# A change to a kernel

A Trainium2 kernel in Tile for eight cores. Each change is traced through the code before it is run; then its result is given, and at the end why.

## The inputs

From the reference program:

~~~python
kernel_name = 'mk_conv_seq_d1_conv_nhwc256_79adce'
def setup_float32(seed: int = 0):
    np.random.seed(seed)
    _w = jnp.asarray
    def _rec_inputs():
        import jax
        import jax.numpy as jnp
        _gk = jax.random.key(0)
        x = -0.0002928 + 1 * jax.random.normal(jax.random.fold_in(_gk, 1), (4, 64, 64, 256), jnp.float32)
        return x
    x = _rec_inputs()
    def _L0_conv_setup():
        import jax, jax.numpy as jnp
        import numpy as np
        key = jax.random.key(0)
        ks = jax.random.split(key, 8)
        B, W, H, C = (4, 64, 64, 256)
        C2 = C // 2
        s = 0.05
        x = jax.random.normal(ks[0], (B, W, H, C), dtype=jnp.float32)
        Wq = jax.random.normal(ks[1], (C, C2), dtype=jnp.float32) * s
        bq = jax.random.normal(ks[2], (C2,), dtype=jnp.float32) * s
        Wk = jax.random.normal(ks[3], (C, C2), dtype=jnp.float32) * s
        bk = jax.random.normal(ks[4], (C2,), dtype=jnp.float32) * s
        Wv = jax.random.normal(ks[5], (C, C), dtype=jnp.float32) * s
        bv = jax.random.normal(ks[6], (C,), dtype=jnp.float32) * s
        gamma = jnp.array([0.5], dtype=jnp.float32)
        return {'x': x, 'Wq': Wq, 'bq': bq, 'Wk': Wk, 'bk': bk, 'Wv': Wv, 'bv': bv, 'gamma': gamma}
    _L0_conv_all = _L0_conv_setup()
    _L0_conv_in = {k: v for k, v in _L0_conv_all.items() if k in ('Wq', 'bq', 'Wk', 'bk', 'Wv', 'bv', 'gamma', )}
    del _L0_conv_all
    return {
        "x": x,
        "L0_conv_Wq": _L0_conv_in["Wq"],
        "L0_conv_bq": _L0_conv_in["bq"],
        "L0_conv_Wk": _L0_conv_in["Wk"],
        "L0_conv_bk": _L0_conv_in["bk"],
        "L0_conv_Wv": _L0_conv_in["Wv"],
        "L0_conv_bv": _L0_conv_in["bv"],
        "L0_conv_gamma": _L0_conv_in["gamma"],
    }
def setup_inputs():
    return {k: jnp.asarray(v).astype(jnp.bfloat16) for k, v in setup_float32(0).items()}
~~~

## The kernel

This version passes the check below.

~~~python
from contextlib import ExitStack
from concourse import bass, masks, mybir
from concourse import replica_groups as RG
from concourse.libnrt import PhysicalAddress
F32 = mybir.dt.float32
I32 = mybir.dt.int32
BF16 = mybir.dt.bfloat16
ACTF = mybir.ActivationFunctionType
ALU = mybir.AluOpType
AX = mybir.AxisListType
ET = mybir.EngineType
CHUNKS = [(0, 512), (512, 512), (1024, 512), (1536, 256), (1792, 256)]
NP = 19
SUMLAG = 2.75
SPREAD = 3
S_MIN = 2.0**-80
S_MAX = 2.0**100
def input_shard_spec():
    return {"x": (("core_a", "core_b"), None, None, None)}
def _peer(arm, r):
    base = arm.logical - arm.logical % 8
    me = RG.logical_to_physical_core_id(arm.logical, arm.node_id_4)
    to = RG.logical_to_physical_core_id(base + r, arm.node_id_4)
    pa = PhysicalAddress.from_phys(to)
    mask = RG.get_dma_mask_from_physical(me, to)
    return dict(pid=pa.pnc, routing_id=arm.pa.rid, dma_engine_mask=mask)
def _n_engines(arm, src, dst):
    base = arm.logical - arm.logical % 8
    a = RG.logical_to_physical_core_id(base + src, arm.node_id_4)
    b = RG.logical_to_physical_core_id(base + dst, arm.node_id_4)
    return bin(RG.get_dma_mask_from_physical(a, b)).count("1")
def kernel(tc, ins, outs):
    nc = tc.nc
    x, out = ins["x"], outs[0]
    xf = x[:, :, :, :].flatten()
    nch = len(CHUNKS)
    h_v = nc.vector.partition_id() % 2
    slot_v = [h_v, 1 - h_v]
    h_a = nc.scalar.partition_id() % 2
    slot_a = [h_a, 1 - h_a]
    with (
        tc.sbuf_pool(name="const", bufs=1) as cp,
        tc.sbuf_pool(name="work", bufs=1) as wp,
        ExitStack() as main,
    ):
        ones = cp.tile([128, 512], BF16, name="ones")
        nc.vector.memset(ones[:], 1.0)
        one1 = cp.tile([1, 1], F32, name="one1")
        nc.vector.memset(one1[:], 1.0)
        ident = cp.tile([128, 128], BF16, name="ident")
        so = cp.tile([128, 2, 16, 128], BF16, name="so")
        xT = cp.tile([128, 2, 8, 2, 128], BF16, name="xT")
        xsrc = xf.rearrange("(c g k j e) -> c g k j e", c=128, g=2, k=2, j=8)
        xr = cp.tile([128, 2, 2, 1024], BF16, name="xr")
        xrsrc = xf.rearrange("(c g a k e) -> c g a k e", c=128, g=2, a=2, k=2)
        wqk = cp.tile([128, 2, 256], BF16, name="wqk")
        wv = cp.tile([128, 2, 256], BF16, name="wv")
        bqk = cp.tile([128, 256], BF16, name="bqk")
        bvt = cp.tile([128, 2], BF16, name="bvt")
        gam = cp.tile([128, 1], BF16, name="gam")
        gbv = cp.tile([128, 2], F32, name="gbv")
        gamf = cp.tile([128, 1], F32, name="gamf")
        tiny = cp.tile([128, 1], F32, name="tiny")
        with tc.high_priority():
            nc.gpsimd.dma_start(out=gam[:], in_=ins["L0_conv_gamma"][:].partition_broadcast(128))
            nc.gpsimd.dma_start(
                out=bvt[:], in_=ins["L0_conv_bv"][:].rearrange("(k p) -> p k", p=128), allow_slow_non_contiguous=True
            )
            masks.make_identity(nc, ident[:])
            nc.gpsimd.memset(tiny[:], 1e-35)
            nc.gpsimd.dma_start(out=bqk[:, 0:128], in_=ins["L0_conv_bq"][:].partition_broadcast(128))
        sh = cp.tile([128, 1], F32, name="sh")
        tl = cp.tile([1, 1], F32, name="tl")
        xn = cp.tile([128, 128], BF16, name="xn")
        for arm in tc.SwitchCoreId([ET.SP], n=128):
            k = arm.logical % 2
            for g in range(2):
                for j0 in range(0, 8, 4):
                    nc.sync.dma_start_transpose(
                        out=xT[:, g, j0 : j0 + 4].rearrange("p j k c -> p (j k) c"),
                        in_=xsrc[:, g, k, j0 : j0 + 4, :].rearrange("c j e -> c (j e)"),
                    )
            nc.sync.dma_start_transpose(out=xn[:], in_=xrsrc[:, 1, 1, k, 896:1024])
        def load_w(dst, name):
            nc.scalar.dma_start(out=dst, in_=ins[name][:, :].rearrange("(k p) d -> p k d", p=128))
        load_w(wqk[:, :, 128:256], "L0_conv_Wk")
        nc.scalar.dma_start(out=bqk[:, 128:256], in_=ins["L0_conv_bk"][:].partition_broadcast(128))
        load_w(wqk[:, :, 0:128], "L0_conv_Wq")
        load_w(wv[:], "L0_conv_Wv")
        nc.scalar.activation(out=tl[:], in_=one1[:], func=ACTF.Exp)
        Q = cp.tile([128, 16, 128], BF16, name="Q")
        Ks = cp.tile([128, 128], BF16, name="Ks")
        Ko, Kr = [cp.tile([128, 2, 8, 128], BF16, name=f"K{o}") for o in "or"]
        Vo, Vr = [cp.tile([128, 2, 4, 2, 256], BF16, name=f"V{o}") for o in "or"]
        wl = CHUNKS[-1][1]
        units = [(ci, 0, 2, 0, CHUNKS[ci][1]) for ci in range(nch - 2)]
        units += [(nch - 2, g, 1, 0, CHUNKS[-2][1]) for g in range(2)]
        units += [(nch - 1, 0, 1, 0, wl)] + [(nch - 1, 1, 1, c, 64) for c in range(0, wl, 64)]
        parts = [[u[4]] for u in units]
        parts[-5] = [128, 64, 64]
        tail = len(units) - 6
        n_tail = sum(len(p) for p in parts[tail:])
        recv = [cp.tile([128, 8, gn, cw], BF16, name=f"recv{i}") for i, (_, _, gn, _, cw) in enumerate(units)]
        lim = cp.tile([128, 16], F32, name="lim")
        flag = cp.tile([128, 16], BF16, name="flag")
        fall = cp.tile([128, 8, 16], BF16, name="fall")
        fint = cp.tile([128, 1], I32, name="fint")
        def kt(rho):
            return (Kr if rho // 8 % 2 else Ko)[:, rho // 16, rho % 8, :]
        def vt(rho):
            return (Vr if rho // 16 else Vo)[:, rho // 8 % 2, rho % 8 // 2, rho % 2, :]
        Qf = Q[:].rearrange("c j d -> c (j d)")
        ov = ovs = out[:, :, :, :].rearrange("b w h c -> b (w h c)").rearrange(
            "b (c g a k n) -> c b k g a n", c=128, g=2, a=2, k=2
        )
        with tc.collective(
            replica_groups=[list(range(8))],
            shared_outs=[Kr[:], Vr[:], fall[:]] + [t[:] for t in recv],
            sems=4 + len(units),
        ) as cc, tc.manual_schedule(engines={ET.PE, ET.DVE, ET.Activation}):
            early_t, early_p = ExitStack(), ExitStack()
            tp = early_t.enter_context(tc.psum_pool(name="early_t", bufs=4))
            qp = early_p.enter_context(tc.psum_pool(name="early_p", bufs=4, side="right"))
            def ps_t(shape, dt=F32):
                return tp.tile(shape, dt, name="t", tag="t", bufs=4)
            def ps_p(shape, dt=F32):
                return qp.tile(shape, dt, name="q", tag="q", bufs=4)
            def ps_e(shape, dt=F32):
                return pe.tile(shape, dt, name="e", tag="e", bufs=2)
            def ps_a(shape, dt=F32):
                return pa.tile(shape, dt, name="a", tag="a", bufs=2)
            warm = ps_t([128, 512])
            for i in range(6):
                nc.tensor.matmul(warm[:], lhsT=ones[:, 0:128], rhs=ones[:], start=True, stop=True)
            bb = bqk[:].rearrange("c (a d) -> c a d", a=2)
            def proj(ps, g, js, c0, c1):
                for i, j in enumerate(js):
                    for k in range(2):
                        nc.tensor.matmul(
                            ps[:, i, :],
                            lhsT=xT[:, g, j, k, :],
                            rhs=wqk[:, k, c0:c1],
                            start=k == 0,
                            stop=k == 1,
                        )
            def kput(ps, g, j0, nj):
                nc.vector.tensor_tensor(
                    out=Ko[:, bass.ds(slot_v[g], 1), j0 : j0 + nj, :].rearrange("c o j d -> c (o j) d"),
                    in0=ps,
                    in1=bb[:, 1:2, :].to_broadcast([128, nj, 128]),
                    op=ALU.add,
                )
            def qput(ps, g, q):
                i0 = g * 8 + 4 * q
                nc.vector.tensor_tensor(
                    out=Q[:, i0 : i0 + 4, :], in0=ps, in1=bb[:, 0:1, :].to_broadcast([128, 4, 128]), op=ALU.add
                )
            def qproj(g, q):
                ps = ps_a([128, 4, 128])
                proj(ps, g, range(4 * q, 4 * q + 4), 0, 128)
                qput(ps[:], g, q)
            vput = []
            def vproj(jp, e, dve=False, alloc=ps_a):
                ps = alloc([128, 2, 256])
                for jj in range(2):
                    for k in range(2):
                        nc.tensor.matmul(
                            ps[:, jj, :],
                            lhsT=wv[:, k, e * 128 : (e + 1) * 128],
                            rhs=xT[:, :, 2 * jp + jj, k, :],
                            start=k == 0,
                            stop=k == 1,
                        )
                jl = 2 * jp % 4
                dst = Vo[:, bass.ds((slot_v if dve else slot_a)[jp // 2], 1), jl : jl + 2, e, :].rearrange(
                    "p o j c -> p (o j) c"
                )
                if dve:
                    put = nc.vector.tensor_scalar(
                        out=dst, in0=ps[:], scalar1=gamf[:, 0:1], scalar2=gbv[:, e : e + 1],
                        op0=ALU.mult, op1=ALU.add,
                    )
                    if jp == 1:
                        tc.declare_no_dep(put.ins, vput[-1].ins, reason="the other half of d', whatever the slot")
                else:
                    put = nc.scalar.activation(
                        out=dst, in_=ps[:], func=ACTF.Identity, bias=gbv[:, e : e + 1], scale=gamf[:, 0:1]
                    )
                vput.append(put)
            def send_k():
                for arm in tc.SwitchCoreId([ET.Pool], n=128):
                    r = arm.logical % 8
                    for i in range(2):
                        cc.remote_dma(Kr[:, i], Ko[:, 1 - i], remote_sem=cc.sems[0], **_peer(arm, r ^ 1))
                    cc.wait_inc(cc.sems[0], 2 * _n_engines(arm, r ^ 1, r), acquire=[Kr[:]])
            def send_v():
                for arm in tc.SwitchCoreId([ET.Pool], n=128):
                    r = arm.logical % 8
                    for i in range(2):
                        cc.remote_dma(Vr[:, i], Vo[:, 1 - i], remote_sem=cc.sems[1], **_peer(arm, r ^ 1))
                    for a in range(2):
                        nc.gpsimd.dma_start(out=xr[:, :, a, :], in_=xrsrc[:, :, a, r % 2, :])
                    cc.wait_inc(cc.sems[1], 2 * _n_engines(arm, r ^ 1, r), acquire=[Vr[:]])
            mx = wp.tile([128, 1], BF16, name="mx")
            m1 = wp.tile([1, 1], BF16, name="m1")
            nshift = cp.tile([128, 1], F32, name="nshift")
            def kproj(g, q):
                ps = ps_p([128, 4, 128])
                proj(ps, g, range(4 * q, 4 * q + 4), 128, 256)
                kput(ps[:], g, 4 * q, 4)
                return ps
            nc.scalar.copy(out=gamf[:], in_=gam[:])
            nc.scalar.activation(out=gbv[:], in_=bvt[:], func=ACTF.Copy, scale=gamf[:, 0:1])
            psk = kproj(0, 0)
            psq = ps_p([128, 4, 128])
            proj(psq, 0, range(4), 0, 128)
            nc.vector.tensor_tensor(out=Ks[:], in0=psk[:, 0, :], in1=bb[:, 1, :], op=ALU.add)
            qput(psq[:], 0, 0)
            kproj(0, 1)
            psq = ps_p([128, 4, 128])
            proj(psq, 0, range(4, 8), 0, 128)
            pse = ps_t([128, 256])
            nc.tensor.matmul(pse[:], lhsT=Ks[:], rhs=Qf[:, 0:256], start=True, stop=True)
            nc.vector.reduce_max(out=mx[:], in_=pse[:], axis=AX.X)
            qput(psq[:], 0, 1)
            v00 = ps_t([128, 2, 256])
            psk = ps_p([128, 4, 128])
            proj(psk, 1, range(4), 128, 256)
            kput(psk[:], 1, 0, 4)
            vproj(0, 0, alloc=lambda shape: v00)
            vproj(0, 1, alloc=ps_t)
            psm = ps_t([1, 128], BF16)
            nc.tensor.transpose(out=psm[:], in_=mx[:], identity=ident[:])
            nc.vector.reduce_max(out=m1[:], in_=psm[:], axis=AX.X)
            psk = ps_p([128, 4, 128])
            proj(psk, 1, range(4, 8), 128, 256)
            kput(psk[:], 1, 4, 4)
            send_k()
            psb = ps_t([128, 1])
            vproj(1, 0, alloc=ps_p)
            nc.tensor.matmul(psb[:], lhsT=ones[0:1, 0:128], rhs=m1[:], start=True, stop=True)
            nc.vector.tensor_scalar(out=sh[:], in0=psb[:], scalar1=-2.0, scalar2=80.0, op0=ALU.mult, op1=ALU.add)
            nc.vector.tensor_scalar(out=nshift[:], in0=psb[:], scalar1=-1.0, scalar2=16.0, op0=ALU.mult, op1=ALU.add)
            nc.vector.tensor_tensor(out=nshift[:], in0=nshift[:], in1=sh[:], op=ALU.min)
            vproj(1, 1, True, alloc=ps_p)
            early_t.close()
            pe = main.enter_context(tc.psum_pool(name="pe", bufs=2))
            fill = [
                lambda: None,
                lambda: (vproj(2, 0, True), qproj(1, 0)),
                lambda: vproj(2, 1, True),
                lambda: vproj(3, 0, True),
                lambda: (vproj(3, 1, True), send_v()),
                lambda: qproj(1, 1),
            ]
            steps = []
            for ci, (n0, w) in enumerate(CHUNKS):
                T = 1024 // w
                for t in range(0, 32, T):
                    steps.append((ci, n0, w, T, t))
            P, acc, acs, pair, rinv = {}, {}, {}, {}, {}
            sfin = {}
            todo = []
            def emit_e(i):
                ci, n0, w, T, t = steps[i]
                ps = ps_e([128, T, w])
                for u in range(T):
                    nc.tensor.matmul(ps[:, u, :], lhsT=kt(t + u), rhs=Qf[:, n0 : n0 + w], start=True, stop=True)
                p = wp.tile([128, T, w], BF16, name="p", tag="p", bufs=NP)
                nc.scalar.activation(out=p[:], in_=ps[:], func=ACTF.Exp, bias=nshift[:, 0:1], scale=1.0)
                P[i] = p
                if t // T % 2:
                    todo.append((i + (4 if i < 12 else 0), i))
            def fold(cur, m, w, dt):
                while m > 1:
                    m //= 2
                    nxt = wp.tile([128, m, w], dt, name="part", tag=f"part{m}{dt}", bufs=1)
                    nc.vector.tensor_tensor(out=nxt[:], in0=cur[:, 0:m, :], in1=cur[:, m : 2 * m, :], op=ALU.add)
                    cur = nxt
                return cur
            def emit_adds(i):
                ci, n0, w, T, t = steps[i]
                j = t // T
                p = P[i]
                pr = wp.tile([128, T, w], BF16, name="pr", tag="pr", bufs=2)
                nc.vector.tensor_tensor(out=pr[:], in0=P[i - 1][:], in1=p[:], op=ALU.add)
                if j == 1:
                    pair[ci] = pr
                    return
                if j == 3:
                    acs[ci] = wp.tile([128, T, w], F32, name="acs", tag="acs", bufs=2)
                src = pair[ci] if j == 3 else acs[ci]
                if ci == nch - 1 and t + T >= 32 - 2 * T:
                    if t + T < 32:
                        nc.vector.tensor_tensor(out=acs[ci][:], in0=src[:], in1=pr[:], op=ALU.add)
                        early = fold(acs[ci], T, w, F32)
                        acs[ci] = early
                    else:
                        late = fold(pr, T, w, BF16)
                        sb = wp.tile([128, 1, w], BF16, name="fold", tag="fold1", bufs=2)
                        nc.vector.tensor_tensor(out=sb[:], in0=src[:], in1=late[:], op=ALU.add)
                        sfin[i + 4] = (ci, sb, w)
                    return
                nc.vector.tensor_tensor(out=acs[ci][:], in0=src[:], in1=pr[:], op=ALU.add)
                if t + T == 32:
                    cur, m = acs[ci], T
                    while m > 1:
                        m //= 2
                        nxt = wp.tile([128, m, w], BF16 if m == 1 else F32, name="fold", tag=f"fold{m}", bufs=2)
                        nc.vector.tensor_tensor(out=nxt[:], in0=cur[:, 0:m, :], in1=cur[:, m : 2 * m, :], op=ALU.add)
                        cur = nxt
                    sfin[i + (4 if ci < SPREAD else 3)] = (ci, cur, w)
            def emit_sum(ci, sb, w):
                ps = ps_e([128, 2, 512])
                nb, b0 = w // 128, CHUNKS[ci][0] // 128
                for b in range(nb):
                    nc.tensor.matmul(
                        ps[:, 1, b : b + 1], lhsT=sb[:, 0, b * 128 : (b + 1) * 128], rhs=ones[:, 0:1],
                        start=True, stop=True,
                    )
                sums = lim[:, b0 : b0 + nb]
                if ci < SPREAD or ci == nch - 1:
                    nc.vector.tensor_scalar(out=sums, in0=ps[:, 1, 0:nb], scalar1=1e-35, scalar2=None, op0=ALU.add)
                else:
                    nc.scalar.activation(out=sums, in_=ps[:, 1, 0:nb], func=ACTF.Identity, bias=tiny[:, 0:1])
                col = wp.tile([128, nb], F32, name="col")
                nc.vector.reciprocal(out=col[:], in_=sums)
                if ci < SPREAD:
                    r = wp.tile([128, w], F32, name="rinv", tag="rinv", bufs=2)
                    rinv[ci] = [r[:, b * 128 : (b + 1) * 128] for b in range(nb)], r
                    row = nc.dram_tensor(f"row{ci}", [w], F32)
                    nc.gpsimd.dma_start(
                        out=row[:].rearrange("(b p) -> p b", p=128), in_=col[:], allow_slow_non_contiguous=True
                    )
                    nc.gpsimd.dma_start(out=r[:], in_=row[:].partition_broadcast(128))
                    return
                hl = []
                for b in range(nb):
                    hi = wp.tile([128, 128], BF16, name="hi", tag="hi", bufs=4)
                    nc.vector.tensor_scalar(
                        out=hi[:], in0=ident[:], scalar1=col[:, b : b + 1], scalar2=None, op0=ALU.mult
                    )
                    hl.append(hi)
                for b in range(nb):
                    lo = wp.tile([128, 128], BF16, name="lo", tag="lo", bufs=4)
                    nc.vector.scalar_tensor_tensor(
                        out=lo[:], in0=ident[:], scalar=col[:, b : b + 1], in1=hl[b][:],
                        op0=ALU.mult, op1=ALU.subtract,
                    )
                    hl[b] = hl[b], lo
                spread.append((i + 2, ci, hl))
            seed = [wp.tile([128, 64], BF16, name=f"seed{i}") for i in range(2)]
            def make_seed():
                nc.vector.tensor_scalar(
                    out=seed[0][:], in0=ident[:, 64:128], scalar1=lim[:, 15:16], scalar2=None, op0=ALU.mult
                )
                nc.vector.scalar_tensor_tensor(
                    out=seed[1][:], in0=ident[:, 64:128], scalar=lim[:, 15:16], in1=seed[0][:],
                    op0=ALU.mult, op1=ALU.subtract,
                )
            spread = []
            def emit_spread(bs):
                _, ci, hl = spread[0]
                if bs[0] == 0:
                    spread_ps.append(ps_e([128, 2, 512]))
                    n_r = 1 if len(bs) > 1 else 2
                    rs = [wp.tile([128, 256 // n_r], F32, name="rinv1", tag=f"rinv{n_r}", bufs=n_r) for _ in range(n_r)]
                    rinv[ci] = [rs[b if n_r > 1 else 0][:, 0 if n_r > 1 else b * 128 :][:, 0:128] for b in range(2)], rs[0]
                ps = spread_ps[-1]
                for b in bs:
                    hi, lo = hl[b]
                    nc.tensor.matmul(ps[:, b, 0:128], lhsT=ones[:, 0:128], rhs=hi[:], start=True, stop=False)
                    nc.tensor.matmul(ps[:, b, 0:128], lhsT=ones[:, 0:128], rhs=lo[:], start=False, stop=True)
                if len(bs) > 1:
                    nc.scalar.copy(out=rinv[ci][1][:].rearrange("p (b n) -> p b n", b=2), in_=ps[:, :, 0:128])
                else:
                    nc.scalar.copy(out=rinv[ci][0][bs[0]], in_=ps[:, bs[0], 0:128])
                    ready.append(True)
                if bs[-1] == 1:
                    spread.pop()
            spread_ps = []
            ready, held = [], []
            def make_flag():
                ok = wp.tile([128, 2, 16], F32, name="ok")
                nc.vector.tensor_scalar(out=ok[:, 0, :], in0=lim[:], scalar1=S_MIN, scalar2=None, op0=ALU.is_ge)
                nc.vector.tensor_scalar(out=ok[:, 1, :], in0=lim[:], scalar1=S_MAX, scalar2=None, op0=ALU.is_le)
                okm = wp.tile([128, 1], F32, name="okm")
                nc.vector.tensor_reduce(out=okm[:], in_=ok[:], axis=AX.XY, op=ALU.min)
                nc.vector.tensor_scalar(
                    out=flag[:], in0=okm[:].to_broadcast([128, 16]), scalar1=0.5, scalar2=None, op0=ALU.is_lt
                )
            def send_flag():
                sem = cc.sems[2 + len(units)]
                cc.remote_dma_broadcast_einops(fall[:], flag[:], remote_sem=sem, repeat="R p f -> S p R f")
                cc.wait_inc(sem, 16, acquire=[fall[:]])
            def put_scaled(ui, ps, c0, w):
                ci, g0, gn, u0, _ = units[ui]
                o = wp.tile([128, gn, w], F32, name="o", tag="o", bufs=2)
                blocks, whole = rinv[ci]
                scale = whole if w > 128 else blocks[c0 // 128][:, c0 % 128 :]
                seeded = ui == len(units) - 1
                nc.vector.tensor_tensor(
                    out=recv[ui][:, 0] if seeded else o[:], in0=ps,
                    in1=scale[:, 0:w].unsqueeze(1).to_broadcast([128, gn, w]),
                    op=ALU.mult,
                )
                return None if seeded else o
            def put_sum(ui, o, c0, w):
                ci, g0, gn, u0, _ = units[ui]
                n0 = CHUNKS[ci][0] + c0
                a0, nn = n0 // 1024, n0 % 1024
                eng = nc.gpsimd if ui == tail else nc.vector
                eng.tensor_tensor(
                    out=recv[ui][:, 0, :, c0 - u0 : c0 - u0 + w], in0=o[:],
                    in1=xr[:, g0 : g0 + gn, a0, nn : nn + w], op=ALU.add,
                )
            def finish_part(ui, ps, c0, w):
                scaled = put_scaled(ui, ps, c0, w)
                send_part(ui, scaled, c0, w)
            def send_part(ui, scaled, c0, w):
                ci, g0, gn, u0, uw = units[ui]
                rc = recv[ui]
                n0 = CHUNKS[ci][0] + u0
                a0, nn = n0 // 1024, n0 % 1024
                if scaled is not None:
                    put_sum(ui, scaled, c0, w)
                last = c0 + w == u0 + uw
                final = ci == nch - 1
                for arm in tc.SwitchCoreId([ET.Pool] + [ET.SP] * last + [ET.Activation] * (final and last), n=128):
                    r = arm.logical % 8
                    if r != 0:
                        src, dst = rc[:, 0, :, c0 - u0 : c0 - u0 + w], rc[:, r, :, c0 - u0 : c0 - u0 + w]
                        if ui >= tail:
                            done = cc.sems[3 + len(units)]
                            cc.remote_dma(dst, src, remote_sem=cc.sems[2 + ui], local_sem=done, **_peer(arm, 0))
                            if ui == len(units) - 1:
                                cc.wait_inc(
                                    done, n_tail * _n_engines(arm, r, 0), block_collective=True,
                                    acquire_for_writing=[t[:, 0] for t in recv[tail:]],
                                )
                        else:
                            cc.remote_dma(dst, src, remote_sem=cc.sems[2 + ui], **_peer(arm, 0))
                    elif last:
                        cc.wait_inc(
                            cc.sems[2 + ui],
                            len(parts[ui]) * sum(_n_engines(arm, s, 0) for s in range(1, 8)),
                            acquire=[rc[:, 1:8]],
                        )
                        for g in range(gn):
                            for k in range(2):
                                eng = nc.scalar if final and k else nc.sync
                                eng.dma_start(
                                    out=ov[:, :, k, g0 + g, a0, nn : nn + uw],
                                    in_=rc[:, :, g, :].rearrange("c (b k) n -> c b k n", k=2)[:, :, k, :],
                                )
            def finish(*part):
                if units[part[0]][0] == nch - 1 and len(ready) <= part[2] // 128:
                    held.append(part)
                else:
                    finish_part(*part)
            av = []
            for ui, (ci, g0, gn, c0, cw) in enumerate(units):
                c = c0
                for pw in parts[ui]:
                    av += [(i, ui, c, pw) for i, s in enumerate(steps) if s[0] == ci]
                    c += pw
            def emit_av(a):
                i, ui, c0, cw = av[a]
                ci, g0, gn, u0, uw = units[ui]
                T, t = steps[i][3], steps[i][4]
                seeded = ui == len(units) - 1
                if t == 0:
                    acc[ui] = ps_e([128, 2, 512]) if c0 == u0 + parts[ui][0] else ps_a([128, 2, 512])
                    for k in range(2 * seeded):
                        nc.tensor.matmul(
                            acc[ui][:, 0, 0:cw], lhsT=xn[:], rhs=seed[k][:], start=k == 0, stop=False
                        )
                for u in range(T):
                    for g in range(g0, g0 + gn):
                        nc.tensor.matmul(
                            acc[ui][:, g - g0, 0:cw],
                            lhsT=vt(t + u)[:, g * 128 : (g + 1) * 128],
                            rhs=P[i][:, u, c0 : c0 + cw],
                            start=(t + u == 0 and not seeded),
                            stop=(t + u == 31),
                        )
                if t + T == 32:
                    finish(ui, acc[ui][:, 0:gn, 0:cw], c0, cw)
            n = len(steps)
            a = done = 0
            def advance(to):
                nonlocal a, done
                while a < len(av) and done < to:
                    done += units[av[a][1]][2] * av[a][3] / (2 * CHUNKS[units[av[a][1]][0]][1])
                    emit_av(a)
                    a += 1
            for i in range(n):
                emit_e(i)
                if i in sfin:
                    emit_sum(*sfin.pop(i))
                if i == 1:
                    early_p.close()
                    pa = main.enter_context(tc.psum_pool(name="pa", bufs=2, side="right"))
                if i < len(fill):
                    fill[i]()
                while todo and todo[0][0] <= i:
                    emit_adds(todo.pop(0)[1])
                lag = 5 if i < 12 else 6 if i < 22 else 7 if i < 32 else 8 if i < 42 else 9 if i < 58 else 8.5
                if spread and i >= spread[0][0]:
                    emit_spread([0, 1])
                advance(i + 1 - lag)
            advance(n - 9 + SUMLAG)
            emit_sum(*sfin.popitem()[1])
            make_flag()
            advance(n - 5)
            emit_spread([0])
            finish_part(*held.pop(0))
            advance(n - 4.5)
            emit_spread([1])
            while held:
                finish_part(*held.pop(0))
            advance(n - 4)
            make_seed()
            send_flag()
            advance(n)
            fm = wp.tile([128, 1], BF16, name="fm")
            nc.vector.tensor_reduce(out=fm[:], in_=fall[:], axis=AX.XY, op=ALU.max)
            psf = ps_e([1, 1])
            nc.tensor.matmul(psf[:], lhsT=fm[:], rhs=ones[:, 0:1], start=True, stop=True)
            nc.vector.tensor_scalar(out=fint[0:1, :], in0=psf[:], scalar1=0.5, scalar2=None, op0=ALU.is_gt)
        redo = nc.values_load(
            fint[0:1, 0:1], min_val=0, max_val=1, skip_runtime_bounds_check_because="a comparison's 0 or 1"
        )
        with tc.If(redo > 0):
            every = nc.dram_tensor("every", [8, 128, 2, 2048], BF16)
            xv = xr[:].rearrange("c g a (i d) -> c g (a i) d", d=128)
            with tc.For_i(0, 16, 1) as i:
                qd = wp.tile([128, 128], BF16, name="qd")
                nc.vector.tensor_copy(out=qd[:], in_=Q[:, bass.ds(i, 1), :].rearrange("c o d -> c (o d)"))
                mxs = wp.tile([128, 4], F32, name="mxs")
                sums = wp.tile([128, 4], F32, name="sums")
                nmax = wp.tile([128, 1], F32, name="nmax")
                tot = wp.tile([128, 1], F32, name="tot")
                pn = [wp.tile([128, 1024], BF16, name="p", tag="p", bufs=NP) for _ in range(4)]
                def energies(k):
                    ps = pe.tile([128, 2, 512], F32, name="e", tag="e", bufs=2)
                    for u in range(2):
                        kh = (Kr if k % 2 else Ko)[:, k // 2, 4 * u : 4 * u + 4, :].rearrange("c j d -> c (j d)")
                        nc.tensor.matmul(ps[:, u, :], lhsT=qd[:], rhs=kh, start=True, stop=True)
                    return ps
                for k in range(4):
                    nc.vector.tensor_reduce(out=mxs[:, k : k + 1], in_=energies(k)[:], axis=AX.XY, op=ALU.max)
                nc.vector.tensor_reduce(out=tot[:], in_=mxs[:], axis=AX.X, op=ALU.max)
                nc.vector.tensor_scalar(out=nmax[:], in0=tot[:], scalar1=-1.0, scalar2=None, op0=ALU.mult)
                for k in range(4):
                    nc.scalar.activation(
                        out=pn[k][:], in_=energies(k)[:].rearrange("p u m -> p (u m)"), func=ACTF.Exp,
                        bias=nmax[:, 0:1], scale=1.0, accum_out=sums[:, k : k + 1],
                    )
                rs = wp.tile([128, 1], F32, name="rs")
                nc.vector.tensor_reduce(out=tot[:], in_=sums[:], axis=AX.X, op=ALU.add)
                nc.vector.reciprocal(out=rs[:], in_=tot[:])
                for k in range(4):
                    nc.vector.tensor_scalar(
                        out=pn[k][:], in0=pn[k][:], scalar1=rs[:, 0:1], scalar2=None, op0=ALU.mult
                    )
                av = pa.tile([128, 2, 512], F32, name="a", tag="a", bufs=2)
                for k in range(4):
                    tp = pe.tile([128, 8, 128], BF16, name="e", tag="e", bufs=2)
                    for u in range(8):
                        nc.tensor.transpose(out=tp[:, u, :], in_=pn[k][:, u * 128 : (u + 1) * 128], identity=ident[:])
                    pt = wp.tile([128, 8, 128], BF16, name="p", tag="p", bufs=NP)
                    nc.scalar.copy(out=pt[:], in_=tp[:])
                    for u in range(8):
                        rho = 8 * k + u
                        for g in range(2):
                            nc.tensor.matmul(
                                av[:, g, 0:128],
                                lhsT=vt(rho)[:, g * 128 : (g + 1) * 128],
                                rhs=pt[:, u, :],
                                start=rho == 0,
                                stop=rho == 31,
                            )
                nc.vector.tensor_tensor(
                    out=so[:, :, bass.ds(i, 1), :].rearrange("c g o d -> c g (o d)"),
                    in0=av[:, :, 0:128],
                    in1=xv[:, :, bass.ds(i, 1), :].rearrange("c g o d -> c g (o d)"),
                    op=ALU.add,
                )
            sf = so.rearrange("c g i d -> c g (i d)")
            with tc.collective(replica_groups=[list(range(8))], shared_outs=[every[:]], sems=1) as c2:
                c2.remote_dma_broadcast_einops(
                    every[:], sf, remote_sem=c2.sems[0], repeat="R c g n -> S R c g n"
                )
                c2.wait_inc(c2.sems[0], 16, acquire=[every[:]])
            ea = every[:].rearrange("r c g (a n) -> r c g a n", a=2)
            for r in range(8):
                for g in range(2):
                    nc.gpsimd.dma_start(
                        out=ovs[:, r // 2, r % 2, g, :, :], in_=ea[r, :, g, :, :]
                    )
~~~

## The check

Each version is built for the chip and then run in the instruction-level simulator with its race detector on. The run must end, and the outputs must be finite and agree with the reference within bounds. A version can fail by a data race, a semaphore race, a deadlock, NaN or inf, wrong values, a read of memory that it has not written, or a refusal by the build. The simulator fills memory that was never written with NaN and refuses most reads of bytes that still belong to an earlier tile. Tile gives a tile its slot at its first write; tiles of one tag take their slots in the order in which the code first writes them, while other ready work may be reordered; a deadlock over slots is found when the kernel is built.

## Change 1, to the kernel above

~~~diff
--- before.py
+++ after.py
@@ -160,7 +160,7 @@
                 proj(ps, g, range(4 * q, 4 * q + 4), 0, 128)
                 qput(ps[:], g, q)
             vput = []
-            def vproj(jp, e, dve=False, alloc=ps_a):
+            def vproj(jp, e, dve=False, alloc=ps_a, alone=True):
                 ps = alloc([128, 2, 256])
                 for jj in range(2):
                     for k in range(2):
@@ -172,21 +172,23 @@
                             stop=k == 1,
                         )
                 jl = 2 * jp % 4
-                dst = Vo[:, bass.ds((slot_v if dve else slot_a)[jp // 2], 1), jl : jl + 2, e, :].rearrange(
-                    "p o j c -> p (o j) c"
-                )
-                if dve:
-                    put = nc.vector.tensor_scalar(
-                        out=dst, in0=ps[:], scalar1=gamf[:, 0:1], scalar2=gbv[:, e : e + 1],
-                        op0=ALU.mult, op1=ALU.add,
-                    )
-                    if jp == 1:
-                        tc.declare_no_dep(put.ins, vput[-1].ins, reason="the other half of d', whatever the slot")
-                else:
-                    put = nc.scalar.activation(
-                        out=dst, in_=ps[:], func=ACTF.Identity, bias=gbv[:, e : e + 1], scale=gamf[:, 0:1]
-                    )
-                vput.append(put)
+                for on_v, j0, nj in [(dve, 0, 2)] if alone else [(False, 0, 1), (True, 1, 1)]:
+                    slot = (slot_v if on_v else slot_a)[jp // 2]
+                    dst = Vo[:, bass.ds(slot, 1), jl + j0 : jl + j0 + nj, e, :].rearrange("p o j c -> p (o j) c")
+                    src = ps[:, j0 : j0 + nj, :]
+                    if on_v:
+                        put = nc.vector.tensor_scalar(
+                            out=dst, in0=src, scalar1=gamf[:, 0:1], scalar2=gbv[:, e : e + 1],
+                            op0=ALU.mult, op1=ALU.add,
+                        )
+                        if not alone:
+                            for other in vput[-2:]:
+                                tc.declare_no_dep(put.ins, other.ins, reason="another j or half of d', whatever the slot")
+                    else:
+                        put = nc.scalar.activation(
+                            out=dst, in_=src, func=ACTF.Identity, bias=gbv[:, e : e + 1], scale=gamf[:, 0:1]
+                        )
+                    vput.append(put)
             def send_k():
                 for arm in tc.SwitchCoreId([ET.Pool], n=128):
                     r = arm.logical % 8
@@ -242,7 +244,7 @@
             nc.vector.tensor_scalar(out=sh[:], in0=psb[:], scalar1=-2.0, scalar2=80.0, op0=ALU.mult, op1=ALU.add)
             nc.vector.tensor_scalar(out=nshift[:], in0=psb[:], scalar1=-1.0, scalar2=16.0, op0=ALU.mult, op1=ALU.add)
             nc.vector.tensor_tensor(out=nshift[:], in0=nshift[:], in1=sh[:], op=ALU.min)
-            vproj(1, 1, True, alloc=ps_p)
+            vproj(1, 1, alloc=ps_p, alone=False)
             early_t.close()
             pe = main.enter_context(tc.psum_pool(name="pe", bufs=2))
             fill = [
~~~

### Trace

1. The diff, hunk by hunk.
 - Hunk 1: `vproj` gains `alone=True`. No buffer changes.
 - Hunk 2: the single evacuation becomes a loop over `(on_v, j0, nj)`. It touches the PSUM tile `ps`, the destination `Vo`, the list `vput` and the `declare_no_dep` calls.
 - Hunk 3: `vproj(1, 1, True, alloc=ps_p)` becomes `vproj(1, 1, alloc=ps_p, alone=False)`. It touches one tile of tag `q`, ScalarE and VectorE.

2. Calls with `alone` left at True. The list is `[(dve, 0, 2)]`, so there is one trip with `j0=0`, `nj=2`. `slot` is `(slot_v if dve else slot_a)[jp // 2]`, the `Vo` slice is `jl + 0 : jl + 0 + 2`, and `src` is `ps[:, 0:2, :]`. For `vproj(0, 0)`, `jl=0` gives 0:2. For `vproj(2, 0, True)`, `jl = 4 % 4 = 0` and the index is 1. For `vproj(3, 1, True)`, `jl = 2` gives 2:4. These equal the old slices. The old `if jp == 1` under `dve` fired only for `(1, 1)`, the one DVE call with that `jp`. No other call loses a declaration.

3. The changed call, by hand: `jp=1`, `e=1`, `jl=2`.
 - Trip one is `(False, 0, 1)`: ScalarE, `slot_a[0]`, `Vo[:, h, 2:3, 1, :]`, source `ps[:, 0:1, :]`.
 - Trip two is `(True, 1, 1)`: VectorE, `slot_v[0]`, `Vo[:, h, 3:4, 1, :]`, source `ps[:, 1:2, :]`.
 - Each destination is `[128, 1, 256]` after the rearrange and each source is `[128, 1, 256]`, so the shapes match. Together they cover the old j range 2:4.

4. Are the operands legal? ACT and DVE may both read fp32 from PSUM. `gamf` and `gbv` are `[P, 1]` fp32 SBUF scalars of one dtype, written by ScalarE before the first projection. The VectorE instruction has a single tensor input in PSUM. The values computed are `gamma*v + gbv` either way: `Identity` with scale and bias on one engine, mult then add on the other. Rounding differs at most slightly. This closes on `func=ACTF.Identity, bias=gbv[:, e : e + 1], scale=gamf[:, 0:1]`.

5. Which instructions does `vput[-2:]` name? Before the call `vput` holds (0,0), (0,1) and (1,0), all ScalarE. Trip one appends the ScalarE put of (1,1). When trip two reaches `for other in vput[-2:]`, the two entries are the put of (1,0) and the ScalarE half of (1,1) itself. Both lose their dependency with the VectorE put.

6. Is removing those edges sound for `Vo`? Against (1,0): `e=0` against `e=1`, so the bytes are disjoint for any slot. Against the ScalarE half: j 2 against j 3, disjoint again. The reason text `another j or half of d', whatever the slot` is true of the destination. It says nothing about the source.

7. What do the two halves share in PSUM? `ps = alloc([128, 2, 256])` is F32: 2 x 256 x 4 = 2048 bytes per partition, exactly one bank. `ps[:, 0, :]` is bytes 0 to 1023 and `ps[:, 1, :]` is bytes 1024 to 2047 of that same bank, on all four quadrants. In the earlier form the undeclared pair was (1,0) and (1,1), which lie in two different tiles of tag `q` with `bufs=4`, hence in different banks. The new pair lies in one bank.

8. Is a read beside a read harmful? The Trainium skill's PSUM page says ScalarE and VectorE accesses to one bank and quadrant must not coincide: read against read raises the collision too, disjoint columns included, and the readers mostly receive wrong data. The tile layer would normally serialize a same-bank pair of two engines within a tensor. That serialization is a dependency between precisely these two instructions, and `tc.declare_no_dep(put.ins, other.ins, ...)` names precisely this pair.

9. Does another chain order them?
 - PE order: matmuls of (1,0), the `psb` matmul, four matmuls of (1,1). Both halves wait on those last matmuls.
 - DVE order: `sh`, `nshift`, `nshift` min, then the put. The inputs of the first three are `psb`, `sh` and `nshift`, and nothing there depends on the ScalarE half.
 - ACT order: the put of (1,0), the ScalarE half, then the first `Exp` of `emit_e(0)`, which needs `nshift`. The ScalarE half comes before that `Exp` and needs nothing from the DVE put.
 - Release of the `ps` slot waits for both readers, which does not order them with each other.
 
 No path leads from either to the other.

10. Could timing keep them apart? The three small `sh`/`nshift` operations may delay DVE, since `psb` is ready just before the (1,1) matmuls. ACT may be held by the (1,0) put. Each half reads 256 columns, hundreds of nanoseconds. Overlap is plausible and no line excludes it. A detector that goes by ordering reports it regardless.

11. Other users of these bytes. `send_v` reads `Vo[:, 1 - i]` later and without a declaration, so its dependencies on both puts remain. The `emit_av` reads through `vt` are likewise tracked. `early_p.close()` at `i == 1` hands the tag `q` banks to `pa`; first writes there wait for the release, which follows both accessors. ACT gains no wait on DVE except `nshift` as before, so no cycle arises. These places are sound.

12. Space: no new tile and no new tag, so sizes stand. `h_a` and `h_v` hold the same parity, so both halves land in one slot.

13. Weighing. Values, coverage, shapes, slots and later consumers hold. The fault found is the pair ScalarE read of `ps[:, 0:1, :]` and VectorE read of `ps[:, 1:2, :]` in one 2 KiB bank, with their only ordering edge removed by `vput[-2:]`. It is met at the last projection before the main loop. What remains uncertain is whether the declaration also drops the bank edge, whose code is not printed. As written it covers the pair as a whole. The forecast is a reported PSUM bank conflict, a data race.

Verdict before the run: it fails with a data race (chance of passing: 22 in 100).

### Result

The version failed with a data race.

~~~text
concourse.bass_interp.WorkerRaceCondition: Worker process crashed during simulation: 1 (exit code 1), 2 (exit code 1), 3 (exit code 1), 4 (exit code 1), 5 (exit code 1), 6 (exit code 1), 7 (exit code 1), 8 (exit code 1)
Worker 1 raised bass_rust.PsumBankConflict: PSUM bank conflict (core 0): Activation READ(q_1295) and the earlier DVE READ(q_1295) both use PSUM bank 5, partitions 0-31, and nothing orders them: the earlier instruction is DVE instruction #15 and engine Activation is only synchronized with DVE instructions through #10. Two engines may not access one 2048-byte PSUM bank within the same 32-partition quadrant at the same time, reads included and whether or not their bytes overlap (here partitions 0-127 on DVE and 0-127 on Activation): the bank is one single-ported RAM per partition and the hardware [cut]
Prior Instruction I-1301 : DVE TensorScalarPtr wait:S[Activation_88]>=5 out=[dt.bfloat16@Vo_781_set:R[DVE_tmp_11379][[4096, 128], [1, 256]]] in=[dt.float32@q_1295_set+256:[[512, 128], [1, 256]], dt.float32@gamf_118_set:[[1, 128], [1, 1]], dt.float32@gbv_117_set+1:[[2, 128], [1, 1]]] op0=AluOpType.mult reverse0=False op1=AluOpType.add reverse1=False apply_transpose=False is_tensor_scalar_addr=False is_scalar_tensor_tensor=False is_tensor_tensor_scan=False negate_second_output=False  update:S[DVE_88]++1 layer=timed_kernel
Current Instruction I-1300 : ACT Activation wait:S[Activation_88]>=6 out=[dt.bfloat16@Vo_781_set:R[Activation_tmp_11389][[4096, 128], [1, 256]]] in=[dt.float32@q_1295_set:[[512, 128], [1, 256]], dt.float32@gbv_117_set+1:[[2, 128], [1, 1]], dt.float32@gamf_118_set:[[1, 128], [1, 1]], 0] func=ActivationFunctionType.Identity  update:S[Activation_88]++1 layer=timed_kernel
~~~

## Trying a fix

Steps 7 to 9 found this: q_1295 is their `ps`, DVE instruction #15 (I-1301) and Activation I-1300 the two halves, meeting in PSUM bank 5. Giving each j its own tag `q` bank cures the sharing and keeps both engines unordered; an ordering edge would give that up.

~~~diff
--- before.py
+++ after.py
@@ -162,9 +162,9 @@
             vput = []
             def vproj(jp, e, dve=False, alloc=ps_a, alone=True):
-                ps = alloc([128, 2, 256])
+                ps = [alloc([128, 2, 256])] * 2 if alone else [alloc([128, 2, 256]) for _ in range(2)]
                 for jj in range(2):
                     for k in range(2):
                         nc.tensor.matmul(
-                            ps[:, jj, :],
+                            ps[jj][:, jj, :],
                             lhsT=wv[:, k, e * 128 : (e + 1) * 128],
                             rhs=xT[:, :, 2 * jp + jj, k, :],
@@ -176,5 +176,5 @@
                     slot = (slot_v if on_v else slot_a)[jp // 2]
                     dst = Vo[:, bass.ds(slot, 1), jl + j0 : jl + j0 + nj, e, :].rearrange("p o j c -> p (o j) c")
-                    src = ps[:, j0 : j0 + nj, :]
+                    src = ps[j0][:, j0 : j0 + nj, :]
                     if on_v:
                         put = nc.vector.tensor_scalar(
~~~

The halves now read different tiles, so no bank is shared, and their `Vo` writes stay disjoint at j 2 and j 3. Tag `q` gets a ninth tile over four slots; the slot it needs was last read by an earlier `kput`, so no cycle forms. The unused half of each tile is never read. The remaining risk is a race over `Vo` that the bank conflict hid, which seems small. Chance of passing: 87 in 100.

The patched version passed the check.

The pass confirms that a bank for each j removes the conflict and that no race over `Vo` was hidden behind it; the patched version was not run on a chip. The patch cures the fault: the two reads stay unordered, now in different banks. It gives up one more tag `q` tile, with half of each of the two tiles unused, and no part of the split. The printed code shows no other place that needs the same mend.

## Why change 1 failed

The rule is in the check's message and on the PSUM page of the Trainium skill: two engines may not access one bank and quadrant at once, reads included. Before the change one instruction evacuated each `vproj` tile, so no two engines read one bank there. A chip would be harmed if the reads overlapped: the run would end with error 1004, and colliding readers mostly get wrong data.

The trace in hindsight. The forecast was right, and by the true cause. Steps 5 and 7 decided it and hold: `vput[-2:]` names the ScalarE half itself, and both halves lie in one 2048-byte bank. The result settles the doubt of step 13, since the pair was left with no order at all, and confirms step 9, that no other chain orders it. Step 10's plausible overlap in time stays unmeasured; the detector needed only the missing order. The patched version keeps both declarations, which bears out step 6: they are sound for `Vo`.

To carry over. When one PSUM tile's evacuation is split between ScalarE and VectorE and a dependency between them is declared away, check the source bank as well as the destination bytes: accesses of two engines to one bank and quadrant, reads included, need an order or separate banks.
